# Setup phase that builds the second-layer weights: each portion split over two PSUM banks, with the drain shared between the scalar and vector engines

A Trainium2 kernel in raw Bass, reviewed for correctness before it was run.

## The reference

~~~python
import numpy as np
import jax
import jax.numpy as jnp
def _softmax(x, axis=-1):
    return jax.nn.softmax(x, axis=axis)
def _gelu(x):
    return jax.nn.gelu(x, approximate=True)
def _silu(x):
    return jax.nn.silu(x)
def _sigmoid(x):
    return jax.nn.sigmoid(x)
def _layernorm(x, axis=-1, eps=1e-05):
    m = jnp.mean(x, axis=axis, keepdims=True)
    v = jnp.var(x, axis=axis, keepdims=True)
    return (x - m) / jnp.sqrt(v + eps)
def _scatter_add(tgt, idx, src, axis=0):
    return tgt.at[idx].add(src)
def _segment_sum(src, seg, n):
    return jax.ops.segment_sum(src, seg, n)
kernel_name = 'mk_rec_standalone_d1_rec_r8_6adf0b'
def setup_inputs(seed: int=0):
    np.random.seed(seed)
    _w = jnp.asarray
    def _rec_inputs():
        import jax
        import jax.numpy as jnp
        _rk = jax.random.key(seed)
        r_x = -0.000611745 + 1.00059 * jax.random.normal(jax.random.fold_in(_rk, 1), (512, 39, 64), jnp.float32)
        return r_x
    r_x = _rec_inputs()
    def _L0_rec_setup():
        import jax, jax.numpy as jnp
        import numpy as np
        B, M, D = (1024, 39, 64)
        H1, H2 = (128, 128)
        def _cin_forward(x, Ws):
            x0 = x
            h = x
            outs = []
            for W in Ws:
                h = jnp.einsum('bid,bjd,ijh->bhd', x0, h, W)
                outs.append(h)
            out = jnp.concatenate(outs, axis=1)
            return out.sum(axis=-1)
        key = jax.random.key(seed)
        kx, k0, k1 = jax.random.split(key, 3)
        x = jax.random.normal(kx, (B, M, D), dtype=jnp.float32)
        W0 = jax.random.uniform(k0, (M, M, H1), minval=-0.05, maxval=0.05, dtype=jnp.float32)
        W1 = jax.random.uniform(k1, (M, H1, H2), minval=-0.05, maxval=0.05, dtype=jnp.float32)
        return {'x': x, 'W0': W0, 'W1': W1}
    _L0_rec_all = _L0_rec_setup()
    _L0_rec_in = {k: v for k, v in _L0_rec_all.items() if k in ('W0', 'W1')}
    del _L0_rec_all
    return {'r_x': r_x, 'L0_rec_W0': _L0_rec_in['W0'], 'L0_rec_W1': _L0_rec_in['W1']}
def reference(r_x, L0_rec_W0, L0_rec_W1):
    import jax
    import jax.numpy as jnp
    def _L0_rec_ref(x, W0, W1):
        import jax, jax.numpy as jnp
        import numpy as np
        B, M, D = (1024, 39, 64)
        H1, H2 = (128, 128)
        def _cin_forward(x, Ws):
            x0 = x
            h = x
            outs = []
            for W in Ws:
                h = jnp.einsum('bid,bjd,ijh->bhd', x0, h, W)
                outs.append(h)
            out = jnp.concatenate(outs, axis=1)
            return out.sum(axis=-1)
        return _cin_forward(x, (W0, W1))
    y = _L0_rec_ref(r_x, L0_rec_W0, L0_rec_W1)
    return y
_drawn_inputs = setup_inputs
def setup_inputs(seed=0):
    import zlib
    import numpy as np
    out = dict(_drawn_inputs(seed))
    spreads = {}
    factors = {}
    for name, (base, spread) in spreads.items():
        noise = np.random.default_rng([zlib.crc32(name.encode()), seed]).standard_normal(out[name].shape)
        drawn = base * np.exp(spread * noise) if base else spread * noise
        out[name] = jnp.asarray(drawn.astype(out[name].dtype))
    for name, factor in factors.items():
        out[name] = (out[name] * factor).astype(out[name].dtype)
    return out
~~~

## The kernel before

This version passed the check below.

~~~python
from contextlib import ExitStack
import concourse.bass as bass
from concourse import mybir
F32 = mybir.dt.float32
ALU = mybir.AluOpType
FIELDS = 39
ONE = 39
HALF = 20
QUARTER = 10
EIGHTH = 5
W_ROWS = 110
X_ROWS = 100
TRI0 = 20
RECT0 = 60
def w_pairs(half):
    base = half * HALF
    rows = [(base + f, base + f) for f in range(HALF)]
    rows += [(base + EIGHTH * e + j, base + EIGHTH * e + k) for e in range(4) for k in range(1, EIGHTH) for j in range(k)]
    rows += [(base + QUARTER * q + a, base + QUARTER * q + EIGHTH + c)
             for q in range(2) for a in range(EIGHTH) for c in range(EIGHTH)]
    assert len(rows) == W_ROWS
    return rows
def x_pairs(half):
    base = half * HALF
    return [(base + a, base + QUARTER + c) for a in range(QUARTER) for c in range(QUARTER)]
def cin_kernel(nc: bass.Bass, x_dense: bass.AP, x_single: bass.AP, w0_square: bass.AP, w0_rows: bass.AP,
               w1: bass.AP, c1_one: bass.AP, c1_first: bass.AP, c1_second: bass.AP, out: bass.AP):
    P, ALL_PAIRS, SLOTS = x_dense.shape
    HID = w1.shape[2]
    PAIRS = 64
    HALF_PAIRS = PAIRS // 2
    BATCHES = ALL_PAIRS // PAIRS
    B = 2 * PAIRS
    BANK = 512
    RING = 7
    PROD = HALF_PAIRS * W_ROWS
    PRODS = 3
    TILES = 4
    WORDS = 53120
    assert SLOTS == 40 and B == P == HID == 128
    ctx = ExitStack()
    with ctx:
        def sem(name):
            return ctx.enter_context(nc.semaphore(name))
        arena = ctx.enter_context(nc.sbuf_tensor("arena", [P, WORDS], F32))
        used = [0]
        def take(words):
            at = used[0]
            used[0] += words
            assert used[0] <= WORDS
            return at
        def view(start, *dims, rows=(0, P)):
            ap = [[WORDS, rows[1] - rows[0]]] + [[step, count] for step, count in dims]
            return bass.AP(arena, rows[0] * WORDS + start, ap)
        c_w0 = [take(SLOTS * HID)]
        c_xa0 = take(HALF * HID)
        c_w0.append(take(SLOTS * HID))
        c_xb0 = take(HALF * 2 * HID)
        s_w0 = take(SLOTS * B)
        s_x0 = take(21 * B)
        prod0 = [take(PROD) for _ in range(PRODS)]
        single0 = take(2 * PAIRS * SLOTS)
        dense0 = [take(HALF_PAIRS * SLOTS) for _ in range(4)]
        ident0 = take(HID)
        out_sb0 = take(2 * HID)
        one_c0 = take(TILES * HID)
        w1_0 = take(FIELDS * HID)
        w0_row0 = take(2 * (W_ROWS + X_ROWS))
        PAIR_ROWS = W_ROWS + X_ROWS
        OTHERS = [FIELDS - HALF, HALF]
        Y_WIDTH = [HALF * n + QUARTER * QUARTER for n in OTHERS]
        w0_raw0 = dense0[0]
        w0_row_raw0 = w0_raw0 + SLOTS * SLOTS
        assert w0_row_raw0 + 4 * PAIR_ROWS <= dense0[2]
        w0_sym0 = c_xa0
        y0 = [c_w0[1], prod0[0]]
        assert y0[0] + HALF * Y_WIDTH[0] <= s_w0 and y0[1] + HALF * Y_WIDTH[1] <= single0
        z_other0 = [s_w0, c_w0[1]]
        z_own0 = [s_w0 + OTHERS[0] * PAIR_ROWS, dense0[2]]
        one_second0 = z_own0[0] + HALF * W_ROWS
        assert one_second0 + TILES * HID <= prod0[0] and z_own0[1] + HALF * W_ROWS <= ident0
        assert z_other0[1] + OTHERS[1] * PAIR_ROWS <= c_xb0
        c1_second0 = prod0[2]
        banks = [ctx.enter_context(nc.psum_tensor(f"stage{i}", [P, BANK], F32)) for i in range(RING)]
        out_ps = ctx.enter_context(nc.psum_tensor("out_ps", [P, BANK], F32))
        ident_zeroed = sem("ident_zeroed")
        ident_ready = sem("ident_ready")
        single_zeroed = sem("single_zeroed")
        z_zeroed = sem("z_zeroed")
        w0_loaded = sem("w0_loaded")
        w0_ready = sem("w0_ready")
        w1_loaded = [sem(f"w1_loaded{i}") for i in range(3)]
        one_loaded = sem("one_loaded")
        one_ready = sem("one_ready")
        c1_first_loaded = sem("c1_first_loaded")
        c1_second_loaded = sem("c1_second_loaded")
        c1_ready = sem("c1_ready")
        z_ready = sem("z_ready")
        filled = sem("filled")
        emptied = sem("emptied")
        dense_loaded = [sem(f"dense_loaded{i}") for i in range(4)]
        single_loaded = [sem(f"single_loaded{i}") for i in range(2)]
        prod_ready = sem("prod_ready")
        batch_done = sem("batch_done")
        out_copied = sem("out_copied")
        out_stored = sem("out_stored")
        W1_PIECES = [(0, 10), (10, 20), (20, FIELDS)]
        PASSES = BATCHES * TILES
        UNITS = 2 * PASSES
        ROWS = [W_ROWS, X_ROWS, W_ROWS, X_ROWS + 9]
        FIRST = [0, 20, 0, 0]
        COUNT = [SLOTS, 20, SLOTS, 21]
        GROUP = [6, 6, 6, 6]
        def groups(tile):
            return [(t, min(GROUP[tile], PAIRS - t)) for t in range(0, PAIRS, GROUP[tile])]
        def in_fours(kind, n):
            return [(kind, i, min(4, n - i)) for i in range(0, n, 4)]
        def weight_banks(half):
            own = FIELDS - OTHERS[half]
            return in_fours("x", OTHERS[half]) + in_fours("other", OTHERS[half]) + in_fours("own", own)
        def first_field(half, kind):
            return HALF * (half if kind == "own" else 1 - half)
        def slot_of(field):
            return field if field < HALF else field + 1
        SETUP_BANKS = FIELDS + sum(len(weight_banks(h)) for h in range(2))
        def banks_through(p):
            counts = [len(groups(t)) for t in range(TILES)]
            return SETUP_BANKS + (p + 1) // TILES * sum(counts) + sum(counts[:(p + 1) % TILES])
        def banks_through_unit(u):
            p, hf = divmod(u, 2)
            if hf:
                return banks_through(p)
            return banks_through(p - 1) + (HALF_PAIRS - 1) // GROUP[p % TILES] + 1
        block = ctx.enter_context(nc.Block())
        @block.gpsimd
        def _(pool):
            ident = view(ident0, (1, HID))
            nc.gpsimd.memset(ident, 0.0).then_inc(ident_zeroed, 1)
            pool.wait_ge(ident_zeroed, 1)
            nc.gpsimd.affine_select(out=ident, in_=ident, compare_op=ALU.not_equal, fill=1.0, base=0,
                                    pattern=[[-1, HID]], channel_multiplier=1).then_inc(ident_ready, 1)
            for h in range(2):
                nc.gpsimd.memset(view(z_own0[h], (1, HALF * W_ROWS)), 0.0).then_inc(z_zeroed, 1)
            nc.gpsimd.memset(view(y0[1] + (HALF - 1) * Y_WIDTH[1], (1, Y_WIDTH[1])), 0.0).then_inc(z_zeroed, 1)
            nc.gpsimd.memset(view(single0, (1, 2 * PAIRS * SLOTS)), 0.0).then_inc(single_zeroed, 1)
        @block.sync
        def _(sp):
            def load_dense(n, hf):
                slot = 2 * (n % 2) + hf
                t0 = n * PAIRS + hf * HALF_PAIRS
                sp.dma_start(view(dense0[slot], (SLOTS, HALF_PAIRS), (1, SLOTS)), x_dense[:, t0:t0 + HALF_PAIRS, :])\
                    .then_inc(dense_loaded[slot], 16)
            def load_single(n, hf):
                t0 = n * PAIRS + hf * HALF_PAIRS
                for s in range(2):
                    rows = (s * P // 2, (s + 1) * P // 2)
                    sp.dma_start(view(single0 + (s * PAIRS + hf * HALF_PAIRS) * SLOTS, (SLOTS, HALF_PAIRS), (1, SLOTS),
                                      rows=rows), x_single[rows[0]:rows[1], t0:t0 + HALF_PAIRS, :])\
                        .then_inc(single_loaded[hf], 16)
            sp.dma_start(view(w0_raw0, (1, SLOTS * SLOTS)), w0_square).then_inc(w0_loaded, 16)
            sp.dma_start(view(w0_row_raw0, (1, 4 * PAIR_ROWS)), w0_rows).then_inc(w0_loaded, 16)
            for i, (f0, f1) in enumerate(W1_PIECES):
                sp.dma_start(view(w1_0 + f0 * HID, (HID, f1 - f0), (1, HID)), w1[:, f0:f1, :])\
                    .then_inc(w1_loaded[i], 16)
            sp.dma_start(view(one_c0, (HID, TILES), (1, HID)), c1_one[0]).then_inc(one_loaded, 16)
            sp.dma_start(view(one_second0, (HID, TILES), (1, HID)), c1_one[1]).then_inc(one_loaded, 16)
            sp.wait_ge(w0_ready, 2)
            for hf in range(2):
                load_dense(0, hf)
            sp.wait_ge(single_zeroed, 1)
            for hf in range(2):
                load_single(0, hf)
            sp.wait_ge(z_ready, 1)
            sp.dma_start(view(c_xb0, (2 * HID, HALF), (1, 2 * HID)), c1_first).then_inc(c1_first_loaded, 16)
            sp.wait_ge(z_ready, 2)
            sp.dma_start(view(c1_second0, (HID, HALF), (1, HID)), c1_second).then_inc(c1_second_loaded, 16)
            for n in range(1, BATCHES):
                for hf in range(2):
                    if n == 1:
                        sp.wait_ge(filled, banks_through_unit(0))
                    else:
                        sp.wait_ge(prod_ready, (n - 1) * 2 * TILES)
                    load_dense(n, hf)
                for hf in range(2):
                    sp.wait_ge(filled, banks_through_unit((n * TILES - 1) * 2 + hf))
                    load_single(n, hf)
        @block.vector
        def _(dve):
            dve.wait_ge(w0_loaded, 32)
            nc.vector.tensor_tensor(view(w0_sym0, (SLOTS, SLOTS), (1, SLOTS)), view(w0_raw0, (SLOTS, SLOTS), (1, SLOTS)),
                                    view(w0_raw0, (1, SLOTS), (SLOTS, SLOTS)), ALU.add).then_inc(w0_ready, 1)
            nc.vector.tensor_tensor(view(w0_row0, (1, 2 * PAIR_ROWS)), view(w0_row_raw0, (1, 2 * PAIR_ROWS)),
                                    view(w0_row_raw0 + 2 * PAIR_ROWS, (1, 2 * PAIR_ROWS)), ALU.add).then_inc(w0_ready, 1)
            dve.wait_ge(one_loaded, 32)
            one_c = view(one_c0, (1, TILES * HID))
            nc.vector.tensor_tensor(one_c, one_c, view(one_second0, (1, TILES * HID)), ALU.add).then_inc(one_ready, 1)
            def mixed_weights(half):
                n, width, y, zf, zn = OTHERS[half], Y_WIDTH[half], y0[half], z_other0[half], z_own0[half]
                near = y + HALF * n
                add = nc.vector.tensor_tensor
                add(view(zf + W_ROWS, (QUARTER, QUARTER), (1, QUARTER), (PAIR_ROWS, n)),
                    view(y + QUARTER * n, (width, QUARTER), (n, QUARTER), (1, n)),
                    view(y + QUARTER * width, (n, QUARTER), (width, QUARTER), (1, n)), ALU.add)
                for q in range(2):
                    row, f = RECT0 + q * EIGHTH * EIGHTH, QUARTER * q
                    add(view(zf + row, (EIGHTH, EIGHTH), (1, EIGHTH), (PAIR_ROWS, n)),
                        view(y + f * width + (f + EIGHTH) * n, (width, EIGHTH), (n, EIGHTH), (1, n)),
                        view(y + (f + EIGHTH) * width + f * n, (n, EIGHTH), (width, EIGHTH), (1, n)), ALU.add)
                    add(view(zn + (1 - q) * QUARTER * W_ROWS + row, (EIGHTH, EIGHTH), (1, EIGHTH), (W_ROWS, QUARTER)),
                        view(near + f * width + EIGHTH * QUARTER, (width, EIGHTH), (QUARTER, EIGHTH), (1, QUARTER)),
                        view(near + (f + EIGHTH) * width, (QUARTER, EIGHTH), (width, EIGHTH), (1, QUARTER)), ALU.add)
                for k in range(1, EIGHTH):
                    row = TRI0 + k * (k - 1) // 2
                    step = EIGHTH * (width + n)
                    add(view(zf + row, (10, 4), (1, k), (PAIR_ROWS, n)),
                        view(y + k * width, (step, 4), (n, k), (1, n)),
                        view(y + k * n, (step, 4), (width, k), (1, n)), ALU.add)
                    step = EIGHTH * (width + QUARTER)
                    for q in range(2):
                        f = QUARTER * q
                        add(view(zn + (1 - q) * QUARTER * W_ROWS + row + 20 * q, (10, 2), (1, k), (W_ROWS, QUARTER)),
                            view(near + (f + k) * width, (step, 2), (QUARTER, k), (1, QUARTER)),
                            view(near + f * width + k * QUARTER, (step, 2), (width, k), (1, QUARTER)), ALU.add)
                for q in range(2):
                    nc.vector.tensor_copy(
                        view(zn + (1 - q) * QUARTER * W_ROWS + QUARTER * q, (1, QUARTER), (W_ROWS, QUARTER)),
                        view(near + QUARTER * q * width, (width + QUARTER, QUARTER), (1, QUARTER)))
                nc.vector.tensor_copy(view(zf, (1, HALF), (PAIR_ROWS, n)), view(y, (width + n, HALF), (1, n)))\
                    .then_inc(z_ready, 1)
            def products(u):
                tile, hf = u // 2 % TILES, u % 2
                slot = 2 * (u // (2 * TILES) % 2) + hf
                if u // 2 % TILES == 0:
                    dve.wait_ge(dense_loaded[slot], 16 * (u // (4 * TILES) + 1))
                if u >= PRODS:
                    dve.wait_ge(filled, banks_through_unit(u - PRODS))
                x, to = dense0[slot] + HALF * (tile // 2), prod0[u % PRODS]
                T = (SLOTS, HALF_PAIRS)
                TO = (W_ROWS, HALF_PAIRS)
                mult = nc.vector.tensor_tensor
                if tile % 2:
                    if tile == 3:
                        nc.vector.tensor_copy(view(to + X_ROWS, TO, (1, 9)), view(x + QUARTER, T, (1, 9)))
                    mult(view(to, TO, (QUARTER, QUARTER), (1, QUARTER)), view(x, T, (1, QUARTER), (0, QUARTER)),
                         view(x + QUARTER, T, (0, QUARTER), (1, QUARTER)), ALU.mult).then_inc(prod_ready, 1)
                    return
                mult(view(to, TO, (1, HALF)), view(x, T, (1, HALF)), view(x, T, (1, HALF)), ALU.mult)
                for k in range(1, EIGHTH):
                    mult(view(to + TRI0 + k * (k - 1) // 2, TO, (10, 4), (1, k)), view(x, T, (EIGHTH, 4), (1, k)),
                         view(x + k, T, (EIGHTH, 4), (0, k)), ALU.mult)
                for q in range(2):
                    done = mult(view(to + RECT0 + q * EIGHTH * EIGHTH, TO, (EIGHTH, EIGHTH), (1, EIGHTH)),
                                view(x + QUARTER * q, T, (1, EIGHTH), (0, EIGHTH)),
                                view(x + QUARTER * q + EIGHTH, T, (0, EIGHTH), (1, EIGHTH)), ALU.mult)
                done.then_inc(prod_ready, 1)
            dve.wait_ge(z_zeroed, 3)
            dve.wait_ge(emptied, HALF)
            mixed_weights(0)
            dve.wait_ge(emptied, FIELDS)
            dve.wait_ge(z_ready, 1)
            mixed_weights(1)
            dve.wait_ge(z_ready, 2)
            for u in range(UNITS):
                if u == 2:
                    dve.wait_ge(c1_first_loaded, 16)
                    dve.wait_ge(c1_second_loaded, 16)
                    c1 = view(c_xb0, (2 * HID, HALF), (1, HID))
                    nc.vector.tensor_tensor(c1, c1, view(c1_second0, (HID, HALF), (1, HID)), ALU.add).then_inc(c1_ready, 1)
                    dve.wait_ge(c1_ready, 1)
                products(u)
        @block.scalar
        def _(act):
            g = 0
            for f in range(FIELDS):
                half = f // HALF
                width = Y_WIDTH[half]
                if f == HALF:
                    act.wait_ge(z_zeroed, 3)
                act.wait_ge(filled, g + 1)
                nc.scalar.copy(view(y0[half] + (f - half * HALF) * width, (1, width)), banks[g % RING][:, 0:width])\
                    .then_inc(emptied, 1)
                g += 1
            for half in range(2):
                for kind, i, n in weight_banks(half):
                    act.wait_ge(filled, g + 1)
                    rows = X_ROWS if kind == "x" else W_ROWS
                    field = first_field(half, kind) + i
                    if kind != "x":
                        to, step = c_w0[half] + slot_of(field) * HID, HID
                    elif half == 0:
                        to, step = c_xa0 + (1 + i) * HID, HID
                    else:
                        to, step = c_xb0 + 2 * HID * i + HID, 2 * HID
                        if i == 0:
                            act.wait_ge(c1_first_loaded, 16)
                    nc.scalar.copy(view(to, (step, n), (1, HID), rows=(0, rows)),
                                   banks[g % RING][0:rows, 0:n * HID].rearrange("p (s h) -> p s h", h=HID))\
                        .then_inc(emptied, 1)
                    g += 1
            def take_out(n):
                act.wait_ge(batch_done, n + 1)
                if n >= 1:
                    act.wait_ge(out_stored, 16 * n)
                nc.scalar.copy(view(out_sb0, (1, 2 * HID)), out_ps[:, 0:2 * HID]).then_inc(out_copied, 1)
                act.wait_ge(out_copied, n + 1)
                act.dma_start(out[n * B:(n + 1) * B, :], view(out_sb0, (1, 2 * HID))).then_inc(out_stored, 16)
            for p in range(PASSES):
                n, tile = divmod(p, TILES)
                rows, count = ROWS[tile], COUNT[tile]
                for t, some in groups(tile):
                    act.wait_ge(filled, g + 1)
                    nc.scalar.copy(view((s_x0 if tile % 2 else s_w0) + 2 * t, (B, count), (1, 2 * some), rows=(0, rows)),
                                   banks[g % RING][0:rows, FIRST[tile] * 2 * some:(FIRST[tile] + count) * 2 * some]
                                   .rearrange("p (s b) -> p s b", b=2 * some))\
                        .then_inc(emptied, 1)
                    g += 1
                if tile == 0 and n >= 1:
                    take_out(n - 1)
            take_out(BATCHES - 1)
            act.wait_ge(out_stored, 16 * BATCHES)
        @block.tensor
        def _(pe):
            def claim(g):
                if g >= RING:
                    pe.wait_ge(emptied, g - RING + 1)
                return banks[g % RING]
            g = 0
            pe.wait_ge(w0_ready, 2)
            for f in range(FIELDS):
                for i, (f0, _) in enumerate(W1_PIECES):
                    if f == f0:
                        pe.wait_ge(w1_loaded[i], 16)
                half = f // HALF
                n, base = OTHERS[half], HALF * half
                q = (f - base) // QUARTER
                bank = claim(g)
                w = view(w1_0 + f * HID, (1, HID))
                nc.tensor.matmul(bank[:, 0:HALF * n].rearrange("p (g i) -> p g i", i=n), w,
                                 view(w0_sym0 + base * SLOTS + HALF * (1 - half), (SLOTS, HALF), (1, n)),
                                 start=True, stop=True)
                nc.tensor.matmul(bank[:, HALF * n:Y_WIDTH[half]].rearrange("p (g i) -> p g i", i=QUARTER), w,
                                 view(w0_sym0 + (base + QUARTER * q) * SLOTS + base + QUARTER * (1 - q),
                                      (SLOTS, QUARTER), (1, QUARTER)), start=True, stop=True).then_inc(filled, 1)
                g += 1
            pe.wait_ge(ident_ready, 1)
            for half in range(2):
                pe.wait_ge(z_ready, half + 1)
                for kind, i0, n in weight_banks(half):
                    bank = claim(g)
                    rows = X_ROWS if kind == "x" else W_ROWS
                    first = W_ROWS if kind == "x" else 0
                    for m in range(n):
                        i = i0 + m
                        z = z_own0[half] + i * W_ROWS if kind == "own" else z_other0[half] + i * PAIR_ROWS + first
                        to = bank[0:rows, m * HID:(m + 1) * HID]
                        nc.tensor.matmul(to, view(w0_row0 + half * PAIR_ROWS + first, (1, rows)),
                                         view(w1_0 + (first_field(half, kind) + i) * HID, (1, HID)), start=True, stop=False)
                        done = nc.tensor.matmul(to, view(z, (1, rows)), view(ident0, (1, HID)), start=False, stop=True)
                    done.then_inc(filled, 1)
                    g += 1
            def sum_pass(p, g):
                tile = p % TILES
                rows = ROWS[tile]
                for t0, some in groups(tile):
                    bank = claim(g)[0:rows, 0:SLOTS * 2 * some].rearrange("p (i b) -> p b i", b=2 * some)
                    for t in range(t0, t0 + some):
                        hf, in_unit = divmod(t, HALF_PAIRS)
                        if in_unit == 0:
                            if tile == 0:
                                pe.wait_ge(single_loaded[hf], 32 * (p // TILES + 1))
                            pe.wait_ge(prod_ready, 2 * p + hf + 1)
                        done = nc.tensor.matmul(
                            bank[:, 2 * (t - t0):2 * (t - t0) + 2, :],
                            view(prod0[(2 * p + hf) % PRODS] + in_unit * W_ROWS, (1, rows)),
                            view(single0 + t * SLOTS, (PAIRS * SLOTS, 2), (1, SLOTS)), start=True, stop=True)
                    done.then_inc(filled, 1)
                    g += 1
                return g
            def weigh_pass(p):
                n, tile = divmod(p, TILES)
                rows = ROWS[tile]
                pe.wait_ge(emptied, banks_through(p))
                if tile == 0:
                    if n == 0:
                        pe.wait_ge(one_ready, 1)
                    else:
                        pe.wait_ge(out_copied, n)
                if p == 3:
                    pe.wait_ge(c1_ready, 1)
                if p < TILES:
                    pe.wait_ge(emptied, SETUP_BANKS)
                s0 = s_x0 if tile % 2 else s_w0
                one_slot = 0 if tile == 1 else 20
                for s in range(COUNT[tile]):
                    sums = view(s0 + s * B, (1, B), rows=(0, rows))
                    if s == one_slot:
                        w, to = view(one_c0 + tile * HID, (1, HID), rows=(0, rows)), out_ps[:, 0:HID]
                    elif tile == 3:
                        w, to = view(c_xb0 + 2 * HID * s, (1, 2 * HID), rows=(0, rows)), out_ps[:, 0:2 * HID]
                    else:
                        c0 = c_xa0 if tile == 1 else c_w0[tile // 2]
                        w, to = view(c0 + s * HID, (1, HID), rows=(0, rows)), out_ps[:, HID:2 * HID]
                    done = nc.tensor.matmul(to, sums, w, start=tile == 0 and s == 0,
                                            stop=tile == TILES - 1 and s == COUNT[tile] - 1, skip_group_check=True)
                if tile == TILES - 1:
                    done.then_inc(batch_done, 1)
            g = sum_pass(0, g)
            for p in range(1, PASSES):
                g = sum_pass(p, g)
                weigh_pass(p - 1)
            weigh_pass(PASSES - 1)
def kernel(r_x, L0_rec_W0, L0_rec_W1):
    import numpy as _np
    import concourse.bacc as _bacc
    from concourse import mybir as _mybir
    from concourse.bass_utils import run_bass_kernel_spmd as _run
    x, w0, w1 = (_np.asarray(a) for a in (r_x, L0_rec_W0, L0_rec_W1))
    batch, fields, dim = x.shape
    hid = w0.shape[2]
    f32 = _np.float32
    by_row = x.reshape(batch // 2, 2, fields, dim).transpose(1, 3, 0, 2).reshape(2 * dim, batch // 2, fields)
    ones = _np.ones((2 * dim, batch // 2, 1), f32)
    square = _np.zeros((hid, 40, 40), f32)
    square[:, :fields, :fields] = w0.transpose(2, 0, 1)
    rows, one = _np.zeros((2, hid, 2, W_ROWS + X_ROWS), f32), _np.zeros((2, 128, 4, hid), f32)
    for half in range(2):
        for r, (f, g) in enumerate(w_pairs(half) + x_pairs(half)):
            if f == ONE or g == ONE:
                continue
            tile, row = (2 * half, r) if r < W_ROWS else (2 * half + 1, r - W_ROWS)
            rows[0, :, half, r] = one[0, row, tile] = w0[f, g]
            if f != g:
                rows[1, :, half, r] = one[1, row, tile] = w0[g, f]
    c1_first, c1_second = _np.zeros((128, HALF, 2 * hid), f32), _np.zeros((128, HALF, hid), f32)
    for r, f in [(r, f) for r, (f, g) in enumerate(x_pairs(1)) if g == ONE] + [(X_ROWS + m, 30 + m) for m in range(9)]:
        c1_first[r, :, :hid] = w0[f, :HALF]
        c1_second[r] = w0[:HALF, f]
    laid_out = (("x_dense", _np.concatenate([by_row, ones], 2)),
                ("x_single", _np.concatenate([by_row[:, :, :HALF], ones, by_row[:, :, HALF:]], 2)),
                ("w0_square", square.reshape(hid, -1)), ("w0_rows", rows.transpose(1, 0, 2, 3).reshape(hid, -1)),
                ("w1", w1.transpose(1, 0, 2)), ("c1_one", one), ("c1_first", c1_first), ("c1_second", c1_second))
    nc = _bacc.Bacc("TRN2", target_bir_lowering=False, num_devices=1)
    arrays, args = {}, []
    for name, a in laid_out:
        a = _np.ascontiguousarray(a)
        arrays[f"in_{name}"] = a
        args.append(nc.dram_tensor(f"in_{name}", a.shape, _mybir.dt.from_np(a.dtype), kind="ExternalInput").ap())
    out_shape = (batch, w0.shape[2] + w1.shape[2])
    args.append(nc.dram_tensor("out", out_shape, _mybir.dt.float32, kind="ExternalOutput").ap())
    cin_kernel(nc, *args)
    r = _run(nc, [arrays], core_ids=[0])
    return r.results[0]["out"]
~~~

## The change

Each portion of the combined weights used to take two accumulating matmuls per field and one scalar-engine copy. The new version issues one wide matmul of up to 512 columns for the `w0_row` term into one bank, and plain PE transposes of the mixed terms into the next bank. The scalar engine copies the first bank into the weight buffer and the vector engine adds the second on top, tracked by `c_copied` and `c_added`. The vector work is also interleaved so that half-0 adds and the first product unit start earlier.

~~~diff
--- before.py
+++ after.py
@@ -95,8 +95,10 @@
         c1_first_loaded = sem("c1_first_loaded")
         c1_second_loaded = sem("c1_second_loaded")
         c1_ready = sem("c1_ready")
         z_ready = sem("z_ready")
+        c_copied = sem("c_copied")
+        c_added = sem("c_added")
         filled = sem("filled")
         emptied = sem("emptied")
         dense_loaded = [sem(f"dense_loaded{i}") for i in range(4)]
         single_loaded = [sem(f"single_loaded{i}") for i in range(2)]
@@ -121,9 +123,18 @@
         def first_field(half, kind):
             return HALF * (half if kind == "own" else 1 - half)
         def slot_of(field):
             return field if field < HALF else field + 1
-        SETUP_BANKS = FIELDS + sum(len(weight_banks(h)) for h in range(2))
+        PORTIONS = [(half, *portion) for half in range(2) for portion in weight_banks(half)]
+        SETUP_BANKS = FIELDS + 2 * len(PORTIONS)
+        def emptied_through(g):
+            return g - 2 * len(PORTIONS)
+        def c_place(half, kind, i, n):
+            if kind != "x":
+                return view(c_w0[half] + slot_of(first_field(half, kind) + i) * HID, (HID, n), (1, HID), rows=(0, W_ROWS))
+            if half == 0:
+                return view(c_xa0 + (1 + i) * HID, (HID, n), (1, HID), rows=(0, X_ROWS))
+            return view(c_xb0 + 2 * HID * i + HID, (2 * HID, n), (1, HID), rows=(0, X_ROWS))
         def banks_through(p):
             counts = [len(groups(t)) for t in range(TILES)]
             return SETUP_BANKS + (p + 1) // TILES * sum(counts) + sum(counts[:(p + 1) % TILES])
         def banks_through_unit(u):
@@ -193,15 +204,17 @@
                                     view(w0_row_raw0 + 2 * PAIR_ROWS, (1, 2 * PAIR_ROWS)), ALU.add).then_inc(w0_ready, 1)
             dve.wait_ge(one_loaded, 32)
             one_c = view(one_c0, (1, TILES * HID))
             nc.vector.tensor_tensor(one_c, one_c, view(one_second0, (1, TILES * HID)), ALU.add).then_inc(one_ready, 1)
-            def mixed_weights(half):
+            def mixed_of_quarters(half):
+                n, width, y, zf = OTHERS[half], Y_WIDTH[half], y0[half], z_other0[half]
+                nc.vector.tensor_tensor(view(zf + W_ROWS, (QUARTER, QUARTER), (1, QUARTER), (PAIR_ROWS, n)),
+                    view(y + QUARTER * n, (width, QUARTER), (n, QUARTER), (1, n)),
+                    view(y + QUARTER * width, (n, QUARTER), (width, QUARTER), (1, n)), ALU.add)
+            def mixed_within_quarters(half):
                 n, width, y, zf, zn = OTHERS[half], Y_WIDTH[half], y0[half], z_other0[half], z_own0[half]
                 near = y + HALF * n
                 add = nc.vector.tensor_tensor
-                add(view(zf + W_ROWS, (QUARTER, QUARTER), (1, QUARTER), (PAIR_ROWS, n)),
-                    view(y + QUARTER * n, (width, QUARTER), (n, QUARTER), (1, n)),
-                    view(y + QUARTER * width, (n, QUARTER), (width, QUARTER), (1, n)), ALU.add)
                 for q in range(2):
                     row, f = RECT0 + q * EIGHTH * EIGHTH, QUARTER * q
                     add(view(zf + row, (EIGHTH, EIGHTH), (1, EIGHTH), (PAIR_ROWS, n)),
                         view(y + f * width + (f + EIGHTH) * n, (width, EIGHTH), (n, EIGHTH), (1, n)),
@@ -253,15 +266,33 @@
                                 view(x + QUARTER * q, T, (1, EIGHTH), (0, EIGHTH)),
                                 view(x + QUARTER * q + EIGHTH, T, (0, EIGHTH), (1, EIGHTH)), ALU.mult)
                 done.then_inc(prod_ready, 1)
             dve.wait_ge(z_zeroed, 3)
+            def add_turned(k):
+                half, kind, i, n = PORTIONS[k]
+                c = c_place(half, kind, i, n)
+                rows = X_ROWS if kind == "x" else W_ROWS
+                bank = banks[(FIELDS + 2 * k + 1) % RING]
+                dve.wait_ge(filled, FIELDS + 2 * k + 2)
+                dve.wait_ge(c_copied, k + 1)
+                nc.vector.tensor_tensor(c, c, bank[0:rows, 0:n * HID].rearrange("p (s h) -> p s h", h=HID), ALU.add)\
+                    .then_inc(c_added, 1)
             dve.wait_ge(emptied, HALF)
-            mixed_weights(0)
+            mixed_of_quarters(0)
+            mixed_within_quarters(0)
             dve.wait_ge(emptied, FIELDS)
             dve.wait_ge(z_ready, 1)
-            mixed_weights(1)
+            mixed_of_quarters(1)
+            for k in range(5):
+                add_turned(k)
+            mixed_within_quarters(1)
             dve.wait_ge(z_ready, 2)
-            for u in range(UNITS):
+            for k in range(5, 20):
+                add_turned(k)
+            products(0)
+            for k in range(20, len(PORTIONS)):
+                add_turned(k)
+            for u in range(1, UNITS):
                 if u == 2:
                     dve.wait_ge(c1_first_loaded, 16)
                     dve.wait_ge(c1_second_loaded, 16)
                     c1 = view(c_xb0, (2 * HID, HALF), (1, HID))
@@ -279,25 +310,16 @@
                 act.wait_ge(filled, g + 1)
                 nc.scalar.copy(view(y0[half] + (f - half * HALF) * width, (1, width)), banks[g % RING][:, 0:width])\
                     .then_inc(emptied, 1)
                 g += 1
-            for half in range(2):
-                for kind, i, n in weight_banks(half):
-                    act.wait_ge(filled, g + 1)
-                    rows = X_ROWS if kind == "x" else W_ROWS
-                    field = first_field(half, kind) + i
-                    if kind != "x":
-                        to, step = c_w0[half] + slot_of(field) * HID, HID
-                    elif half == 0:
-                        to, step = c_xa0 + (1 + i) * HID, HID
-                    else:
-                        to, step = c_xb0 + 2 * HID * i + HID, 2 * HID
-                        if i == 0:
-                            act.wait_ge(c1_first_loaded, 16)
-                    nc.scalar.copy(view(to, (step, n), (1, HID), rows=(0, rows)),
-                                   banks[g % RING][0:rows, 0:n * HID].rearrange("p (s h) -> p s h", h=HID))\
-                        .then_inc(emptied, 1)
-                    g += 1
+            for k, (half, kind, i, n) in enumerate(PORTIONS):
+                act.wait_ge(filled, g + 1)
+                rows = X_ROWS if kind == "x" else W_ROWS
+                if half == 1 and kind == "x" and i == 0:
+                    act.wait_ge(c1_first_loaded, 16)
+                nc.scalar.copy(c_place(half, kind, i, n),
+                               banks[g % RING][0:rows, 0:n * HID].rearrange("p (s h) -> p s h", h=HID)).then_inc(c_copied, 1)
+                g += 2
             def take_out(n):
                 act.wait_ge(batch_done, n + 1)
                 if n >= 1:
                     act.wait_ge(out_stored, 16 * n)
@@ -320,10 +342,16 @@
             act.wait_ge(out_stored, 16 * BATCHES)
         @block.tensor
         def _(pe):
             def claim(g):
-                if g >= RING:
-                    pe.wait_ge(emptied, g - RING + 1)
+                last = g - RING
+                if last >= SETUP_BANKS:
+                    pe.wait_ge(emptied, emptied_through(last + 1))
+                elif last >= FIELDS:
+                    portion, turned = divmod(last - FIELDS, 2)
+                    pe.wait_ge(c_added if turned else c_copied, portion + 1)
+                elif last >= 0:
+                    pe.wait_ge(emptied, last + 1)
                 return banks[g % RING]
             g = 0
             pe.wait_ge(w0_ready, 2)
             for f in range(FIELDS):
@@ -342,23 +370,22 @@
                                  view(w0_sym0 + (base + QUARTER * q) * SLOTS + base + QUARTER * (1 - q),
                                       (SLOTS, QUARTER), (1, QUARTER)), start=True, stop=True).then_inc(filled, 1)
                 g += 1
             pe.wait_ge(ident_ready, 1)
-            for half in range(2):
+            for k, (half, kind, i, n) in enumerate(PORTIONS):
                 pe.wait_ge(z_ready, half + 1)
-                for kind, i0, n in weight_banks(half):
-                    bank = claim(g)
-                    rows = X_ROWS if kind == "x" else W_ROWS
-                    first = W_ROWS if kind == "x" else 0
-                    for m in range(n):
-                        i = i0 + m
-                        z = z_own0[half] + i * W_ROWS if kind == "own" else z_other0[half] + i * PAIR_ROWS + first
-                        to = bank[0:rows, m * HID:(m + 1) * HID]
-                        nc.tensor.matmul(to, view(w0_row0 + half * PAIR_ROWS + first, (1, rows)),
-                                         view(w1_0 + (first_field(half, kind) + i) * HID, (1, HID)), start=True, stop=False)
-                        done = nc.tensor.matmul(to, view(z, (1, rows)), view(ident0, (1, HID)), start=False, stop=True)
-                    done.then_inc(filled, 1)
-                    g += 1
+                rows = X_ROWS if kind == "x" else W_ROWS
+                first = W_ROWS if kind == "x" else 0
+                nc.tensor.matmul(claim(g)[0:rows, 0:n * HID], view(w0_row0 + half * PAIR_ROWS + first, (1, rows)),
+                                 view(w1_0 + (first_field(half, kind) + i) * HID, (1, n * HID)),
+                                 start=True, stop=True).then_inc(filled, 1)
+                bank = claim(g + 1)
+                for m in range(i, i + n):
+                    z = z_own0[half] + m * W_ROWS if kind == "own" else z_other0[half] + m * PAIR_ROWS + first
+                    done = nc.tensor.transpose(bank[0:rows, (m - i) * HID:(m - i + 1) * HID], view(z, (1, rows)),
+                                               view(ident0, (1, HID)))
+                done.then_inc(filled, 1)
+                g += 2
             def sum_pass(p, g):
                 tile = p % TILES
                 rows = ROWS[tile]
                 for t0, some in groups(tile):
@@ -378,18 +405,18 @@
                 return g
             def weigh_pass(p):
                 n, tile = divmod(p, TILES)
                 rows = ROWS[tile]
-                pe.wait_ge(emptied, banks_through(p))
+                pe.wait_ge(emptied, emptied_through(banks_through(p)))
                 if tile == 0:
                     if n == 0:
                         pe.wait_ge(one_ready, 1)
                     else:
                         pe.wait_ge(out_copied, n)
                 if p == 3:
                     pe.wait_ge(c1_ready, 1)
                 if p < TILES:
-                    pe.wait_ge(emptied, SETUP_BANKS)
+                    pe.wait_ge(c_added, len(PORTIONS))
                 s0 = s_x0 if tile % 2 else s_w0
                 one_slot = 0 if tile == 1 else 20
                 for s in range(COUNT[tile]):
                     sums = view(s0 + s * B, (1, B), rows=(0, rows))
~~~

## The check

The check is the build for the chip, then a run in the instruction-level simulator with its race detector on. The run must end, and the outputs must be finite and agree with the reference within bounds. The ways it can end:

A. it passes
B. a data race: two accesses to the same memory (SBUF, PSUM or DRAM) that nothing orders, a PSUM bank conflict among them
C. a semaphore race: a wait that different increments can meet, or an increment or clear that is not ordered with a wait and can change what the wait sees
D. deadlock or hang: instructions wait on each other for ever, whether the build finds the cycle, the simulator stops, or the run times out
E. NaN or inf turns up in an output or on the way
F. wrong values: finite, but they differ from the reference by more than the check allows
G. a read of memory that was never written or still holds another tile's data, or an access out of bounds
H. the build refuses the kernel: no space, an operand or instruction that the hardware rules do not allow, or a check of the builder such as low-precision accumulation
I. the chip stops the program with an error

## The review, before the run

**Counts.** `weight_banks` gives 15 portions per half (x 5, other 5, own 5), so `len(PORTIONS)` is 30 and `SETUP_BANKS` is 39 + 60 = 99. `emptied` no longer counts the 60 portion banks, and `emptied_through(g) = g - 60` corrects for that in `claim` and `weigh_pass`. For a previous user in 39..98, `divmod(last - FIELDS, 2)` selects `c_copied` for the first bank and `c_added` for the second. PE, ACT (`g += 2`) and DVE (`FIELDS + 2 * k + 1`) agree on bank numbers. Each new semaphore has one incrementing engine, in order.

**Progress.** While DVE runs `mixed_within_quarters(1)` after add 4, PE stops at bank 57, which needs `c_added >= 6`. That vector block needs nothing further from PE. `products(0)` waits only for the dense load, which depends on `w0_ready`. ACT's wait on `c1_first_loaded` depends on `z_ready >= 1`. No cycle.

**PSUM.** DVE reads odd-offset banks after `filled >= FIELDS + 2 * k + 2`, and ACT reads even-offset ones after `g + 1`. PE reuses a bank only after its drain. The output is at most 512 fp32 columns, one bank. The fp32 transpose has shape [128, rows] to [rows, 128], which is legal. The transposes here do not accumulate, so clearing bits across the bank does no harm.

**Aliased SBUF.**
- `w0_sym0` lies in `c_xa0`. ACT's first copy there waits for `filled >= 40`, after all the field matmuls. Safe.
- `y0[1]` lies over the product slots. `products(0)` follows `z_ready >= 2`. Safe.
- `z_own0[1]` lies over `dense0[2]` and `dense0[3]`. The reload waits for `filled >= 105`, after every transpose. Safe.
- `y0[0]` reaches into `c_xb0`. The c1 load waits for `z_ready >= 1`, and ACT waits for that load. Safe.
- `z_other0 = [s_w0, c_w0[1]]`: the half-1 mixed terms occupy the buffer that receives the half-1 weights. This place deserves the least trust.

**Working out that last alias.** Take offsets from `c_w0[1]`. Portion k = 20 is `(1, "other", 0, 4)`. Its field base is `HALF * (1 - 1) = 0`, so `c_place` is columns 0..511 on partitions 0..109. PE's transposes for the same portion read `z_other0[half] + m * PAIR_ROWS`, which is [0,110), [210,320), [420,530) and [630,740). The first three overlap the destination.

PE issues the wide matmul with `.then_inc(filled, 1)`, which takes `filled` to 80, and then the transposes, which take it to 81. ACT waits `act.wait_ge(filled, g + 1)` with g = 79, so 80 is enough. It may then run `nc.scalar.copy(c_place(...))` over the mixed terms while the transposes still have to read them. `claim(g + 1)` concerns only an older bank. DVE's wait for 81 protects its own add but comes after ACT's write.

Portion 21 has the same defect: it writes [512,1024) while field 4 is read at [840,950). From portion 22 the write [1024,1536) lies below the first read at 1680. "Own" portions start after `filled >= 90`, when all "other" transposes are complete.

In the old code one `filled` increment followed the identity matmuls, so the copy could not start before z had been read. Later fields were safe because 210·m lies above 128·(i + 4). Splitting the bank removed that edge for a portion's own fields. The result is an unordered write after read between ACT and PE on SBUF. The race detector should report it regardless of timing; without the detector, z could be replaced by partial weights and give finite wrong values.

**Numerics.** Adding in fp32 on DVE in place of PSUM accumulation is harmless. All buffers that are read have been written.

Chances: A 4%, B 89%, C 1%, D 1%, E 0.5%, F 2.5%, G 0.5%, H 1%, I 0.5%.

Forecast: B.

## The result

The version failed with a data race.

~~~text
RaceCondition: Single-core race (core 0)
WRITE(arena) without proper synchronization with prior op READ(arena) which is PE instruction #178, but this WRITE is only synchronized with PE instructions through #177.
Prior Instruction I-1224 :  PE Matmult wait:S[c_copied]>=18 out=[dt.float32@stage3_set:[[512, 110], [1, 128]]] in=[dt.float32@arena_set+46528:[[53120, 128], [1, 128]], dt.float32@arena_set+7680:[[53120, 128], [1, 110]]] start_tensor_calc=True stop_tensor_calc=True is_transpose=True tile_size=(128, 128) tile_position=(0, 0) 
Current Instruction I-554 : ACT TensorCopy wait:S[filled]>=80 out=[dt.float32@arena_set+7680:[[53120, 110], [1, 512]]] in=[dt.float32@stage2_set:[[512, 110], [1, 512]]]  update:S[c_copied]++1
~~~

## The repair

A later version passed the same check. Against the failing version:

~~~diff
--- before.py
+++ after.py
@@ -312,7 +312,7 @@
                     .then_inc(emptied, 1)
                 g += 1
             for k, (half, kind, i, n) in enumerate(PORTIONS):
-                act.wait_ge(filled, g + 1)
+                act.wait_ge(filled, g + (2 if half == 1 and kind != "x" else 1))
                 rows = X_ROWS if kind == "x" else W_ROWS
                 if half == 1 and kind == "x" and i == 0:
                     act.wait_ge(c1_first_loaded, 16)
~~~

## Why

**The fault.** Three facts meet.

First, two buffers share an address: `z_other0 = [s_w0, c_w0[1]]`. The half-1 mixed terms lie where the half-1 weights will go. Summing the `take` calls (5120 + 2560) puts `c_w0[1]` at word 7680. Both accesses in the message name this address.

Second, the change gives each portion two increments of `filled`. The wide matmul carries `.then_inc(filled, 1)`, and the transposes that read z carry the second through `done.then_inc(filled, 1)`.

Third, the scalar engine waits only for the first: `act.wait_ge(filled, g + 1)`. That edge protects the PSUM bank it reads. It does not cover the SBUF range it writes.

**The trip in the message.**
- Portions 0 to 14 belong to half 0. Portions 15 to 19 are the half-1 "x" group, so k = 20 is `(1, "other", 0, 4)`.
- Its banks are 39 + 40 = 79 and 80, which modulo 7 are stage2 and stage3. ACT waits for `filled` >= 80, and `c_place` gives words 7680 to 8191 on 110 rows.
- The first transpose reads 7680 to 7789. Its `claim(80)` looks back to bank 73: `divmod(34, 2)` is (17, 0), hence `c_copied` >= 18. Both waits are printed.
- The PE count fits too. There are 78 field matmuls, then 24 + 24 + 25 for half 0 and 25 for the half-1 "x" group, 176 in all. #177 is then the wide matmul of portion 20 and #178 its first transpose.

The value 80 proves completion through #177 only. #178 and the next two transposes also read inside the written range (210 to 319, and 420 to 529 in part). The vector engine's wait for 81 comes too late, because its add follows `c_copied`.

Portion 21 has the same defect on paper. It writes offsets 512 to 1023 from `c_w0[1]`, and field 4 is read at 840 to 949. The run stopped at the first report and did not show this.

The version before had one increment per portion, after the matmuls that read z. The bank wait therefore also ordered the overwrite.

**The repair.** `act.wait_ge(filled, g + (2 if half == 1 and kind != "x" else 1))` makes portion 20 wait for 81, which PE raises after the last transpose of that portion. This is a real cure: it adds the missing edge from read to overwrite. Later fields stay safe because field m is read from 210·m, above the end of the write at 128·(i + 4).

It adds no cycle. PE's claim of bank 80 needs the copy of portion 17, and its claim of bank 82 needs that of portion 18. Neither needs the copy that now waits longer.

The condition is wider than the overlap requires. From portion 22 the write starts at 1024 and ends at 1535, below that portion's first read at 1680. The "own" portions read their z from `dense0[2]`, and their first copy already waits for 90, after every "other" transpose. Restricting the wait to portions 20 and 21 would be enough by this arithmetic (not run).

The `c_copied`/`c_added` logic in `claim`, `emptied_through`, the vector adds and the interleaving of `products(0)` are unchanged in the passing version and have nothing to do with the fault.

**Not settled.** No run shows the values the failing version would have produced.

## On a chip

Yes, it could: the Trainium skill's architecture overview says the engines run in parallel, ordered only by semaphores, and that unsynced access to the same memory is a real hazard. By the code, ACT could replace mixed terms with `w0_row` products before PE has read them, which would give finite wrong weights. Whether PE usually reads first on a chip is not shown.

## The review in hindsight

The review was right in letter, place and mechanism. The deciding step was to treat `z_other0 = [s_w0, c_w0[1]]` as the least trusted alias and put numbers on it: portion 20, write 0 to 511, reads at 0, 210, 420 and 630, `filled` 80 against 81. The tool names the same wait value and the same address.

It also checked why neither of the other waits helps: `claim(g + 1)` concerns an older bank, and the vector engine's wait for 81 comes after ACT's write. Its comparison with the older code, where one increment followed the matmuls that read z, explains why the alias had been harmless. Its remark that the overlap is gone from portion 22 on agrees with the arithmetic, so the repair covers more portions than it must. No real flaw shows in the steps that led to the forecast.

## What to carry to other kernels

When one completion increment is split into two, list everything the old wait ordered, including the reuse of the producer's input buffers, not only the bank the consumer reads. In an arena with hand-made aliases, compare the consumer's write range with the producer's remaining reads, trip by trip and in words. A wait on an early increment proves at most the instructions up to that increment; reads issued after it need a wait on a later increment or another ordering edge.
